# A change to a kernel

A Trainium2 kernel in raw Bass. Each change is traced through the code before it is run; then its result is given, and at the end why.

## The inputs

From the reference program:

~~~python
kernel_name = 'mk_metaformer_d1_conv_nhwc256_r2_9c6d52'
~~~

The reference program's inputs, by name, type and shape:

~~~text
x: float32 [1, 256, 64, 128]
L0_conv_protein_pair: float32 [1, 256, 256, 64]
L0_conv_compound_pair: float32 [1, 64, 64, 64]
L0_conv_z_mask: float32 [1, 256, 64, 1]
L0_conv_ln_w: float32 [128]
L0_conv_ln_b: float32 [128]
L0_conv_lnc_w: float32 [64]
L0_conv_lnc_b: float32 [64]
L0_conv_gate_w: float32 [128, 64]
L0_conv_gate_b: float32 [64]
L0_conv_lin_w: float32 [128, 64]
L0_conv_lin_b: float32 [64]
L0_conv_eg_w: float32 [128, 128]
L0_conv_eg_b: float32 [128]
L0_conv_as_w: float32 [64, 128]
L0_conv_as_b: float32 [128]
L0_ffn_Wr: float32 [128, 8]
L0_ffn_br: float32 [8]
L0_ffn_ln_g: float32 [8, 128]
L0_ffn_ln_b: float32 [8, 128]
L0_ffn_W1: float32 [8, 128, 512]
L0_ffn_b1: float32 [8, 512]
L0_ffn_W2: float32 [8, 512, 128]
L0_ffn_b2: float32 [8, 128]
~~~

## The kernel

This version passes the check below. Parts that the changes do not touch are left out, as marked.

~~~python
import numpy as np
import concourse.bass as bass
from concourse import mybir
from contextlib import ExitStack
f32 = mybir.dt.float32
bf16 = mybir.dt.bfloat16
ALU = mybir.AluOpType
ACT = mybir.ActivationFunctionType
AX = mybir.AxisListType
P = 128
NP, NC, E, C = 256, 64, 128, 64
IC = NP // P
TG = 4
GROUPS = IC * NC // TG
GH = GROUPS // IC
XB = 4
# ... lines 17 to 33 stand in the diff
BATCHES = ((0, 0, NC), (1, 0, SPLIT), (1, SPLIT, NC))
AHEAD = 7
BIG = 3.0e38
f16 = mybir.dt.float16
i32 = mybir.dt.int32
u32 = mybir.dt.uint32
def pipeline(eng, count, unroll, stages, depth=2, before=None, after=None):
    longest = max(max(lag) if isinstance(lag, tuple) else lag for lag, _ in stages)
    peel = -(-(longest + depth) // unroll)
    def step(n, u, top):
        for lag, stage in stages:
            if isinstance(lag, tuple):
                at_work = [not isinstance(n, int) or 0 <= n - l < top for l in lag]
                if any(at_work):
                    stage(n, u, at_work)
                continue
            if isinstance(n, int) and not 0 <= n - lag < top:
                continue
            stage(n - lag, (u - lag) % unroll)
    for n in range(peel * unroll):
        if before and n % unroll == 0:
            before(n)
        step(n, n % unroll, count)
    if after:
        assert after[0] >= count - 1
    with eng.Fori(peel, count // unroll) as t:
        if before:
            before(t * unroll)
        for u in range(unroll):
            step(t * unroll + u, u, count)
    if after and after[0] == count - 1:
        after[1]()
    for n in range(count, count + longest):
        if before and n % unroll == 0:
            before(n)
        step(n, n % unroll, count)
        if after and after[0] == n:
            after[1]()
def wait_reuse(eng, sem, n, depth, base=0):
    if isinstance(n, int) and n < depth:
        if base:
# ... lines 75 to 82 stand in the diff
        def sem(name):
            return ctx.enter_context(nc.semaphore(name))
        PPb = sb("PPb", [P, P, IC * C])
        AB = sb("AB", [P, IC, C, NC])
# ... lines 87 to 90 left out
        rows = sb("rows", [P, NC, ROW])
        xr = rows[:, :, :].rearrange("p j r -> p (j r)")[:, 0:XS * TG * E].rearrange("p (s t e) -> p s t e", s=XS, t=TG)
        work = sb("work", [P, 5632])
# ... lines 94 to 120 left out
        ident = Wr_ident[:, NE:]
# ... lines 122 to 131 left out
        xk = ABTf[:, 0:2048].rearrange("p (s t e) -> p s t e", s=4, t=TG)
# ... lines 133 to 168 stand in the diff
        W1s = flat[:, 8192:12288].rearrange("p (e h) -> p e h", e=NE)
        W2s = flat[:, 12288:16384].rearrange("p (e k d) -> p e k d", e=NE, k=HC)
        b1r = CPz[0:1, :, :].rearrange("p c j -> p (c j)")
        ABf = AB[:, :, :, :].rearrange("p h c j -> p (h c j)")
# ... lines 173 to 196 stand in the diff
            "w_loaded u_loaded v_setup p_setup t_setup cp_loaded cp_done "
# ... lines 198 to 200 left out
            "x1T_psum x1T_copied x1_kept logit_psum logit_done "
# ... lines 202 to 208 stand in the diff
        g_loaded = [sem(f"g_loaded{u}") for u in range(4)]
        pp_loaded = [sem(f"pp_loaded{u}") for u in range(IC)]
# ... lines 211 to 219 stand in the diff
        block = ctx.enter_context(nc.Block())
        x3 = x.rearrange("o (p h) j e -> (o h) p j e", p=P)
        g4 = g_dram.rearrange("p (n q) -> p n q", n=GROUPS)
        NW, NV = 8, 9
        out_rows = out.rearrange("o i j e -> (o i j) e")
        @block.sync
        def _(sp):
# ... lines 227 to 231 left out
            def load_x(n, u):
                wait_reuse(sp, s.x_normP, n, XS)
                wait_reuse(sp, s.x_normA, n, XS)
                sp.dma_start(xr[:, u, :, :].rearrange("p t e -> p (t e)"),
                             xg[bass.ds(n // GH, 1), :, bass.ds(n % GH, 1), :].rearrange("h p n q -> p (h n q)")).then_inc(x_loaded[u], 16)
# ... lines 237 to 239 left out
                if u % 4 == 0:
                    for q in range(2):
                        sp.dma_start(CPraw[q * C:(q + 1) * C, bass.ds(n * 2, 8), :],
# ... lines 243 to 249 stand in the diff
                        sp.wait_ge(g_stored[v], 16 * (GROUPS // 4))
                else:
                    sp.wait_ge(s.tail_done, 1)
                sp.wait_ge(s.blk_done, 8 * (h + 1))
                def load_gates(n, u):
                    wait_reuse(sp, s.x1_kept, n, 4, GH * h)
                    wait_reuse(sp, s.x1T_psum, n, 4, GH * h)
                    sp.dma_start(gr[:, u, :, :].rearrange("p t e -> p (t e)"),
                                 g4[:, bass.ds(n + GH * h, 1), :].rearrange("p a q -> p (a q)")).then_inc(g_loaded[u], 16)
                    sp.dma_start(xk[:, u, :, :].rearrange("p t e -> p (t e)"),
                                 xg[h:h + 1, :, bass.ds(n, 1), :].rearrange("h p n q -> p (h n q)")).then_inc(g_loaded[u], 16)
# ... lines 261 to 264 left out
            sp.dma_start(W1s, W1.rearrange("e d h -> d e h")).then_inc(fw_loaded, 16)
            sp.dma_start(W2s, W2.rearrange("e (k p) d -> p e k d", p=P)).then_inc(fw_loaded, 16)
            sp.dma_start(b1r, b1.rearrange("(o e) d -> o (e d)", o=1)).then_inc(fw_loaded, 16)
# ... lines 268 to 282 stand in the diff
            sp.wait_ge(s.tbl_done, 1)
# ... lines 284 to 304 stand in the diff
            pool.memset(allone[:, :], 1.0).then_inc(s.p_setup, 1)
            pool.memset(meanw[:, :], 1.0 / P).then_inc(s.p_setup, 1)
            pool.memset(run[:, :], 0.0).then_inc(s.p_setup, 1)
            pool.wait_ge(s.p_setup, 10)
            pool.affine_select(out=ident[:, :], in_=ident[:, :], compare_op=ALU.not_equal, fill=1.0,
                               base=0, pattern=[[-1, P]], channel_multiplier=1).then_inc(s.p_setup, 1)
            pool.tensor_copy(K8[:, :], K8i).then_inc(s.p_setup, 1)
            pool.tensor_copy(IG[:, :], IGi[:, :]).then_inc(s.p_setup, 1)
            pool.tensor_copy(tau[:, :], taui[:, :]).then_inc(s.p_setup, 1)
            pool.affine_select(out=tri[:, :], in_=tri[:, :], compare_op=ALU.is_ge, fill=0.0,
                               base=-1, pattern=[[1, P]], channel_multiplier=-1).then_inc(s.p_setup, 1)
# ... lines 316 to 336 left out
            for h in range(IC):
# ... lines 338 to 355 left out
                def scatter(j0, j1):
                    for j in range(j0, j1):
                        pool.indirect_dma_start(row_dram, bass.IndirectOffsetOnAxis(ap=idx[:, j:j + 1], axis=0),
                                                rows[:, j, :], None).then_inc(scattered, 16)
                if h == 0:
                    pipeline(pool, GH, 2, [((0, X1LAG), power)])
                    pool.wait_ge(s.tail, 12)
                    set_keep(0)
                else:
                    for g in range(AHEAD):
                        move_rows(g)
# ... lines 367 to 372 stand in the diff
                            move_rows(AHEAD + i // 2)
                        if i == GH:
                            pool.wait_ge(s.tail_done, 2)
                        if i >= GH:
# ... lines 377 to 410 stand in the diff
            row = lambda a: a.rearrange("(o n) -> o n", o=1)
            with nc.allow_non_contiguous_dma(reason="vectors of weights"):
# ... lines 413 to 430 left out
            def norm_x(n, u):
# ... lines 432 to 435 left out
                for t in (2, 3):
                    c = u % XB * TG + t
                    i = act.activation(zh[:, u % 2, t, :], xr[:, u, t, :], ACT.Identity, bias=xsh[:, v, c:c + 1],
                                       scale=xrs[:, v, c:c + 1])
# ... lines 440 to 465 left out
            for h in range(IC):
# ... lines 467 to 501 left out
                def weights(b):
                    _, j0, j1 = BATCHES[b]
# ... lines 504 to 511 left out
                if h:
# ... lines 513 to 518 left out
                    act.activation(gbT, ps[7][:, 0:2 * NE], ACT.Copy).then_inc(s.gb_kept, 1)
                    act.wait_ge(s.gb_kept, 1)
                    for e in range(NE):
                        a = act.activation(Am[:, e, :], ident[:, :], ACT.Identity, bias=gbT[:, NE + e:NE + e + 1], scale=gbT[:, e:e + 1])
                    a.then_inc(s.am_done, 1)
                weights(2 * h)
# ... lines 525 to 547 stand in the diff
            def stat_x(b):
# ... lines 549 to 618 left out
            for n in range(GROUPS + 2):
# ... lines 620 to 624 left out
                    dve.memset(CPz[:, :, :], 0.0).then_inc(s.v_setup, 1)
# ... lines 626 to 632 stand in the diff
            def choose(b):
                h, j0, j1 = BATCHES[b]
                nj, c = j1 - j0, choices[b]
                tails = [TAIL * b]
                def tail(i):
                    i.then_inc(s.tail, 1)
                    tails[0] += 1
                    dve.wait_ge(s.tail, tails[0])
                over = lambda a, shape: a.rearrange("p (t o) -> p t o", o=1).broadcast_to(shape)
# ... lines 642 to 649 left out
                for r in range(2):
# ... lines 651 to 654 left out
                    if r == 0:
                        tail(dve.tensor_tensor(c.oh, k8, bc(c.m12[:, S1, :]), ALU.is_equal))
                        tail(dve.scalar_tensor_tensor(L[:, j0:j1, :], c.oh, -BIG, L[:, j0:j1, :], ALU.mult, ALU.add))
                dve.tensor_tensor(c.m12[:, DL, :], c.m12[:, M2, :], c.m12[:, M1, :], ALU.subtract)
# ... lines 659 to 673 stand in the diff
                tail(dve.tensor_copy(tot[:, :], c.rank[:, :, nj - 1:nj].rearrange("p g o -> p (g o)")))
                dve.tensor_scalar(c.base, IG[:, :], float(CAP), -1.0, ALU.mult, ALU.add)
                sh, dv = (rows[:, j0:j1, q:q + 1].rearrange("p j o -> p (j o)") for q in (SH, RS))
                tail(dve.tensor_tensor(sh, sh, dv, ALU.mult))
                dve.tensor_tensor(c.base, c.base, run[:, :], ALU.add)
# ... lines 679 to 695 stand in the diff
            for h in range(IC):
# ... lines 697 to 734 left out
                def deviations(i, u, at_work):
# ... lines 736 to 739 left out
                    if at_work[1]:
                        at = bass.ds((i - X1LAG - 1) * TG, TG)
# ... lines 742 to 756 left out
                def gate_b(n, u4):
# ... lines 758 to 762 left out
                    dve.tensor_tensor(gr[:, u4, :, :], gr[:, u4, :, :], xk[:, u4, :, :], ALU.add).then_inc(s.x1_done, 1)
# ... lines 764 to 767 left out
            def step(i):
# ... lines 769 to 801 stand in the diff
                fs[0] += 1
# ... lines 803 to 812 left out
            for r in range(3):
                fstep(dve.tensor_copy(b2p[:, r, :], b2s))
                if r < 2:
# ... lines 816 to 847 stand in the diff
            pe.wait_ge(s.v_setup, 2)
# ... lines 849 to 871 left out
                i.then_inc(s.proj_done, 1)
# ... lines 873 to 881 stand in the diff
                        pe.wait_ge(s.blk_done, 8 * h)
# ... lines 883 to 944 left out
                    pe.wait_ge(s.gb_kept, 1)
# ... lines 946 to 952 stand in the diff
            for e in range(NE):
# ... lines 954 to 956 left out
                pe.matmul(ps[e % 4][:, :], mean16, b1r[:, e * H:(e + 1) * H], start=False, stop=True).then_inc(s.ft_setup, 1)
# ... lines 958 to 1011 stand in the diff
    nc = bacc.Bacc("TRN2", target_bir_lowering=False, num_devices=1)
    arrays, args = {}, []
    for name in INS:
# ... lines 1015 to 1026 stand in the diff
    + ["L0_ffn_" + n for n in "Wr br ln_g ln_b W1 b1 W2 b2".split()]
~~~

## The check

Each version is built for the chip and then run in the instruction-level simulator with its race detector on. The run must end, and the outputs must be finite and agree with the reference within bounds. A version can fail by a data race, a semaphore race, a deadlock, NaN or inf, wrong values, a read of memory that it has not written, or a refusal by the build. The simulator fills memory that was never written with NaN and refuses most reads of bytes that still belong to an earlier tile.

## Change 1, to the kernel above

~~~diff
--- before.py
+++ after.py
@@ -17,17 +17,21 @@
 XS = 16
 NE, D, H = 8, 128, 512
 HC = H // P
-NPAIR = NE * (NE - 1) // 2
+NL = NE - 1
+NG = 2 * NL
 N = NP * NC
 RB = 2
 TR = RB * P
 CAP = N + TR
 CT = CAP // TR
-RING = 4
-TILES = -(-((N + NPAIR * (TR - 1)) // TR) // RING) * RING
+RING = 10
+TP = -(-((N + NL * (TR - 1)) // TR) // RING) * RING
+ROWS = NL * CAP + TR
 SCALE = 16.0
 ROW = D + 8
-R1, RS, SH, WLO, WHI, TOK = range(D, D + 6)
+R1, RS, SH, WLO, WHI, TOK, POS = range(D, D + 7)
+XN = ROW
+ROW2 = ROW + D
 X1LAG = 4
 STEPS = GH + X1LAG
 SPLIT = 28
@@ -75,8 +79,28 @@
             eng.wait_ge(sem, base)
         return
     eng.wait_ge(sem, n + (base - depth + 1))
+def two_lists(eng, stages, before=None):
+    longest = max(lag for lag, _ in stages)
+    assert longest + 2 <= RING and TP % RING == 0
+    def fixed(t0, t1):
+        for t in range(t0, t1):
+            if before and t % RING == 0:
+                before(t)
+            for lag, stage in stages:
+                n = t - lag
+                if 0 <= n < 2 * TP:
+                    stage(n, n % RING, n // RING, n // TP)
+    fixed(0, RING)
+    for p in range(2):
+        with eng.Fori(p * TP // RING + 1, (p + 1) * TP // RING) as i:
+            if before:
+                before(i * RING)
+            for v in range(RING):
+                for lag, stage in stages:
+                    stage(i * RING + (v - lag), (v - lag) % RING, i + (v - lag) // RING, p)
+        fixed((p + 1) * TP, (p + 1) * TP + (longest if p else RING))
 def build(nc, x, pp, cp, z_mask, ln_w, ln_b, lnc_w, lnc_b, gate_w, gate_b, lin_w, lin_b, eg_w, eg_b,
-          as_w, as_b, Wr, br, ffn_g, ffn_b, W1, b1, W2, b2, pairs, out, g_dram, row_dram):
+          as_w, as_b, Wr, br, ffn_g, ffn_b, W1, b1, W2, b2, out, g_dram, row_dram, row2_dram):
     with ExitStack() as ctx:
         def sb(name, shape, dt=f32):
             return ctx.enter_context(nc.sbuf_tensor(name, shape, dt))
@@ -133,36 +157,35 @@
         L = work[:, 3072:3584].rearrange("p (j e) -> p j e", e=NE)
         M1, M2, S1, S2, DL, LT, PA, PB, PT, PID = range(10)
         idx = sb("idx", [P, NC], u32)
-        tot = sb("tot", [P, NPAIR], bf16)
-        run = sb("run", [P, NPAIR])
-        IG = sb("IG", [P, NPAIR])
-        IGi = work[:, 5568:5568 + NPAIR].bitcast(i32)
-        pairT = sb("pairT", [P, 2, NPAIR])
+        tot = sb("tot", [P, NG], bf16)
+        run = sb("run", [P, NG])
+        IG = sb("IG", [P, NG])
+        IGi = work[:, 5568:5568 + NG].bitcast(i32)
         tri = sb("tri", [P, P], bf16)
         allone = sb("allone", [P, P], bf16)
         meanw = sb("meanw", [P, P])
-        pad = work[:, 1536:1536 + RB * ROW].rearrange("p (b r) -> p b r", b=RB)
         tokid = sb("tokid", [P, IC, NC], i32)
         tau = sb("tau", [P, 1])
         taui = work[:, 5608:5609].bitcast(i32)
-        nti = work[:, 0:2 * NPAIR].bitcast(i32).rearrange("p (v g) -> p v g", v=2)
-        ntf = work[:, 64:64 + 8 * NPAIR].rearrange("p (v g) -> p v g", v=8)
+        nti = work[:, 0:2 * NG].bitcast(i32).rearrange("p (v g) -> p v g", v=2)
+        ntf = work[:, 64:64 + 8 * NG].rearrange("p (v g) -> p v g", v=8)
         Q = work[:, 320:328]
         gbM = sb("gbM", [2 * NE, 2 * NE])
-        TAIL, FSTEPS = 27, 16
-        first_row = work[0:1, 512:512 + P].bitcast(i32)
-        experts = work[0:1, 768:768 + 2 * P + 4].bitcast(i32).rearrange("p (n v) -> p n v", v=2)
+        TAIL, FSTEPS = 25, 16
+        EL = 4
+        first_row = work[0:1, 512:512 + 2 * TP].bitcast(i32)
+        experts = work[0:1, 768:768 + EL + 2 * TP + RING].bitcast(i32)
         class Choice:
             def __init__(self, space, nj, eqs, oh, rank, ohp, keep, m12, base):
                 def take(start, size):
                     return space[:, start:start + size]
                 self.eqs = take(eqs, NE * nj).rearrange("p (j e) -> p j e", e=NE)
                 self.oh = take(oh, NE * nj).rearrange("p (j e) -> p j e", e=NE)
-                self.rank = take(rank, NPAIR * nj).rearrange("p (g j) -> p g j", g=NPAIR)
-                self.ohp = take(ohp, NPAIR * nj // 2).bitcast(bf16).rearrange("p (g j) -> p g j", g=NPAIR)
-                self.keep = take(keep, NPAIR * nj // 2).bitcast(bf16).rearrange("p (g j) -> p g j", g=NPAIR)
+                self.rank = take(rank, NG * nj).rearrange("p (g j) -> p g j", g=NG)
+                self.ohp = take(ohp, NG * nj // 2).bitcast(bf16).rearrange("p (g j) -> p g j", g=NG)
+                self.keep = take(keep, NG * nj // 2).bitcast(bf16).rearrange("p (g j) -> p g j", g=NG)
                 self.m12 = take(m12, 10 * nj).rearrange("p (v j) -> p v j", v=10)
-                self.base = take(base, NPAIR)
+                self.base = take(base, NG)
         flat = PPb[:, :, :].rearrange("p a b -> p (a b)")
         W1h = flat[:, 0:4096].bitcast(f16).rearrange("p (e r h) -> p e r h", e=NE, r=2)
         W2h = flat[:, 4096:8192].bitcast(f16).rearrange("p (e r k d) -> p e r k d", e=NE, r=2, k=HC)
@@ -173,24 +196,25 @@
         b2s = ABf[0:1, 0:NE * D]
         b2p = ABf[0:1, 1024:2560].bitcast(bf16).rearrange("p (r n) -> p r n", r=3)
         b2K = ABf[:, 2560:3072].bitcast(bf16)
-        nk = NPAIR * SPLIT // 2
+        nk = NG * SPLIT // 2
         at = 4480 + 2 * NE * SPLIT
         choices = [Choice(work, NC, 0, 512, 1024, 2816, 3712, 4608, 5376),
                    Choice(ABf, SPLIT, 4480, 4480 + NE * SPLIT, at, at + 2 * nk, at + 3 * nk, at + 4 * nk, at + 4 * nk + 10 * SPLIT),
                    Choice(work, NC - SPLIT, 0, 512, 1024, 2816, 3712, 4608, 5376)]
-        at += 4 * nk + 10 * SPLIT + NPAIR
-        choices[2].keep = ABf[:, at:at + NPAIR * (NC - SPLIT) // 2].bitcast(bf16).rearrange("p (g j) -> p g j", g=NPAIR)
+        at += 4 * nk + 10 * SPLIT + NG
+        choices[2].keep = ABf[:, at:at + NG * (NC - SPLIT) // 2].bitcast(bf16).rearrange("p (g j) -> p g j", g=NG)
+        at += NG * (NC - SPLIT) // 2
+        pad = ABf[:, at:at + RB * ROW2].rearrange("p (b r) -> p b r", b=RB)
+        assert at + RB * ROW2 <= IC * C * NC
         gbn = ABf[0:2 * NE, 3072:3200]
         gbT = ABf[:, 3200:3216]
         Am = ABf[:, 3328:4352].rearrange("p (e m) -> p e m", e=NE)
         Hf = ABf[:, 0:2 * RB * H].rearrange("p (e q h) -> p e q h", e=2, q=2)
-        Hp = ABf[:, 4096:8192].bitcast(f16).rearrange("p (s r k t) -> p s r k t", s=4, r=2, k=HC)
+        Hp = rows[:, :, :].rearrange("p j r -> p (j r)")[:, 0:RING // 2 * 2 * H].bitcast(f16).rearrange(
+            "p (s r k t) -> p s r k t", s=RING // 2, r=2, k=HC)
         Bf = B[:, :, :].rearrange("p j c -> p (j c)")
-        Rw = Bf[:, 0:RING * RB * ROW].rearrange("p (s b r) -> p s b r", s=RING, b=RB)
-        xn = Bf[:, 1088:2112].rearrange("p (s b d) -> p s b d", s=RING, b=RB)
-        xTp = Bf[:, 2112:2624].bitcast(f16).rearrange("p (s r t) -> p s r t", s=2, r=2)
-        acc = Bf[:, 2624:3648].rearrange("p (s b d) -> p s b d", s=RING, b=RB)
-        token = Bf[:, 3648:3648 + RING * RB].bitcast(u32).rearrange("p (s b) -> p s b", s=RING)
+        xTp = Bf[:, 0:RING // 2 * TR].bitcast(f16).rearrange("p (s r t) -> p s r t", s=RING // 2, r=2)
+        Rw = flat[:, 8192:8192 + RING * RB * ROW2].rearrange("p (s b r) -> p s b r", s=RING, b=RB)
         mean16 = ABf[0:1, 4352:4480]
         ps = [ctx.enter_context(nc.psum_tensor(f"ps{i}", [P, 512], f32)) for i in range(8)]
         S = {n: sem(n) for n in (
@@ -202,7 +226,7 @@
             "rs_kept tail w_given rank_psum keep_set tail_done "
             "table Q_done tbl_psum cnt_done tbl_done pads_out pad_set "
             "gbM_step f_step ft_setup gb_kept am_done w1_high w2_high b3f_dma "
-            "norm_next token_next store_next token_kept xn_done xT_psum xT_hi xT_lo y_first y_done".split())}
+            "store_next xn_done xT_psum xT_hi xT_lo y_psum y_done".split())}
         s = type("S", (), S)
         x_loaded = [sem(f"x_loaded{u}") for u in range(XS)]
         g_stored = [sem(f"g_stored{u}") for u in range(4)]
@@ -211,9 +235,7 @@
         moved = [sem(f"moved{u}") for u in range(4)]
         scattered = sem("scattered")
         fw_loaded = sem("fw_loaded")
-        h_psum, h_done = ([sem(f"{name}{q}") for q in range(4)] for name in ("h_psum", "h_done"))
-        h_parts = [sem(f"h_parts{q}") for q in range(4)]
-        y_psum = [sem(f"y_psum{e}") for e in range(2)]
+        h_psum, h_done, h_parts = ([sem(f"{name}{q}") for q in range(2)] for name in ("h_psum", "h_done", "h_parts"))
         r_loaded = [sem(f"r_loaded{u}") for u in range(RING)]
         o_stored = [sem(f"o_stored{u}") for u in range(RING)]
         HB = (2, 3, 6, 7)
@@ -243,7 +265,6 @@
                                      cpv[:, bass.ds(n * 2, 8), :]).then_inc(s.cp_loaded, 16)
             for n in range(GROUPS):
                 load_x(n, n % XS)
-            sp.dma_start(pairT[:, :, :], pairs.rearrange("(o r) g -> o r g", o=1).broadcast_to([P, 2, NPAIR])).then_inc(s.cp_loaded, 16)
             for h in range(IC):
                 if h == 0:
                     for v in range(4):
@@ -268,15 +289,17 @@
             sp.dma_start(gbn[0:NE, :], ffn_g).then_inc(fw_loaded, 16)
             sp.dma_start(gbn[NE:, :], ffn_b).then_inc(fw_loaded, 16)
             sp.dma_start(b2s, b2.rearrange("(o e) d -> o (e d)", o=1)).then_inc(fw_loaded, 16)
-            sp.wait_ge(s.pad_set, 3)
-            sp.dma_start(row_dram[NPAIR * CAP:NPAIR * CAP + TR, :].rearrange("(p b) r -> p b r", b=RB), pad).then_inc(s.pads_out, 16)
+            sp.wait_ge(s.pad_set, 2)
+            lists = ((row_dram, ROW), (row2_dram, ROW2))
+            for rows_of, width in lists:
+                sp.dma_start(rows_of[NL * CAP:ROWS, :].rearrange("(p b) r -> p b r", b=RB), pad[:, :, 0:width]).then_inc(s.pads_out, 16)
             sp.wait_ge(s.cnt_done, 1)
-            with sp.Fori(0, NPAIR // 4) as quad:
-                _, counts = nc.values_load_multi_w_load_instructions(nti[0:1, 1, bass.ds(quad * 4, 4)], [mybir.EngineType.SP],
+            for v, (rows_of, width) in enumerate(lists):
+                _, counts = nc.values_load_multi_w_load_instructions(nti[0:1, 1, v * NL:(v + 1) * NL], [mybir.EngineType.SP],
                                                                      min_val=0, max_val=N)
-                for k in range(4):
-                    sp.dma_start(row_dram[bass.ds((quad * 4 + k) * CAP + counts[k], TR), :].rearrange("(p b) r -> p b r", b=RB),
-                                 pad).then_inc(s.pads_out, 16)
+                for g in range(NL):
+                    sp.dma_start(rows_of[bass.ds(counts[g] + g * CAP, TR), :].rearrange("(p b) r -> p b r", b=RB),
+                                 pad[:, :, 0:width]).then_inc(s.pads_out, 16)
             sp.wait_ge(s.f_step, FSTEPS)
             for r in range(3):
                 sp.dma_start(b2K[r:r + 1, :], b2p[:, r, :]).then_inc(s.b3f_dma, 16)
@@ -284,21 +307,23 @@
             for u in range(4):
                 sp.wait_ge(moved[u], 16 * NC // 4)
             sp.wait_ge(scattered, 16 * NC)
-            sp.wait_ge(s.pads_out, 16 * (NPAIR + 1))
-            def load_tile(n, u):
-                if not isinstance(n, int) or n >= RING:
-                    sp.wait_ge(s.y_done, n - (RING - 1))
-                    sp.wait_ge(s.token_kept, n - (RING - 1))
-                first = sp.value_load(first_row[:, bass.ds(n, 1)], min_val=0, max_val=NPAIR * CT)
-                sp.dma_start(Rw[:, u, :, :].rearrange("p b r -> p (b r)"),
-                             row_dram[bass.ds(first * TR, TR), :].rearrange("(p b) r -> p (b r)", b=RB)).then_inc(r_loaded[u], 16)
-            pipeline(sp, TILES, RING, [(0, load_tile)], depth=RING)
+            sp.wait_ge(s.pads_out, 16 * (NG + 2))
+            def load_tile(n, u, c, p):
+                if isinstance(n, int) and n == TP:
+                    for v in range(RING):
+                        sp.wait_ge(o_stored[v], 16 * RB * (TP // RING))
+                elif not isinstance(n, int) or n >= RING:
+                    sp.wait_ge(o_stored[u], c * (16 * RB))
+                first = sp.value_load(first_row[:, bass.ds(n, 1)], min_val=0, max_val=NL * CT)
+                rows_of, width = lists[p]
+                sp.dma_start(Rw[:, u, :, 0:width], rows_of[bass.ds(first * TR, TR), :].rearrange("(p b) r -> p b r", b=RB)).then_inc(r_loaded[u], 16)
+            two_lists(sp, [(0, load_tile)])
         @block.gpsimd
         def _(pool):
             pool.memset(half[:, :], -0.5).then_inc(s.p_setup, 1)
             pool.memset(ident[:, :], 0.0).then_inc(s.p_setup, 1)
             pool.iota(K8i[:, :], pattern=[[-1, NE]], base=NE, channel_multiplier=0).then_inc(s.p_setup, 1)
-            pool.iota(IGi[:, :], pattern=[[1, NPAIR]], base=0, channel_multiplier=0).then_inc(s.p_setup, 1)
+            pool.iota(IGi[:, :].rearrange("p (l g) -> p l g", l=2), pattern=[[0, 2], [1, NL]], base=0, channel_multiplier=0).then_inc(s.p_setup, 1)
             pool.iota(taui[:, :], pattern=[[0, 1]], base=0, channel_multiplier=1).then_inc(s.p_setup, 1)
             pool.iota(tokid[:, :, :], pattern=[[NC, IC], [1, NC]], base=0, channel_multiplier=IC * NC).then_inc(s.p_setup, 1)
             pool.memset(tri[:, :], 1.0).then_inc(s.p_setup, 1)
@@ -367,6 +392,9 @@
                     pool.wait_ge(s.blk_done, 16)
                     set_keep(1)
                     set_keep(2)
+                    pool.memset(pad[:, :, :], 0.0).then_inc(s.pad_set, 1)
+                    pool.wait_ge(s.pad_set, 1)
+                    pool.memset(pad[:, :, TOK:POS + 1].bitcast(i32), 1 << 20).then_inc(s.pad_set, 1)
                     for i in range(STEPS):
                         power(i, i % 2, [i < GH, i >= X1LAG])
                         if i % 2 == 0 and AHEAD + i // 2 < GH:
@@ -377,34 +405,22 @@
                             scatter(TG * (i - GH), TG * (i - GH + 1))
                     scatter(TG * X1LAG, SPLIT)
                     pool.wait_ge(s.tail_done, 3)
-                    pool.memset(pad[:, :, 0:TOK], 0.0).then_inc(s.pad_set, 1)
-                    pool.memset(pad[:, :, TOK + 1:], 0.0).then_inc(s.pad_set, 1)
-                    pool.memset(pad[:, :, TOK:TOK + 1].bitcast(i32), 1 << 20).then_inc(s.pad_set, 1)
                     scatter(SPLIT, NC)
             last_token = pool.to_reg(N - 1)
-            def norm_tile(n, u):
-                pool.wait_ge(r_loaded[u], (n // RING) * 16 + 16)
-                wait_reuse(pool, s.xT_psum, n, RING)
-                pool.sem_inc(s.norm_next, 1)
-                for b in range(RB):
-                    i = pool.tensor_scalar(xn[:, u, b, :], Rw[:, u, b, 0:D], Rw[:, u, b, RS:RS + 1], Rw[:, u, b, SH:SH + 1], ALU.mult, ALU.add)
-                i.then_inc(s.xn_done, 1)
-            def keep_token(n, u):
-                pool.wait_ge(r_loaded[u], (n // RING) * 16 + 16)
-                if not isinstance(n, int) or n >= RING:
-                    pool.wait_ge(o_stored[u], (n // RING) * 16 * RB)
-                pool.sem_inc(s.token_next, 1)
-                pool.tensor_copy(token[:, u, :], Rw[:, u, :, TOK:TOK + 1].rearrange("p b o -> p (b o)").bitcast(u32)).then_inc(s.token_kept, 1)
-            def store_tile(n, u):
-                pool.wait_ge(s.token_kept, n + 1)
+            last_row = pool.to_reg(ROWS - 1)
+            def store_tile(n, u, c, p):
                 pool.wait_ge(s.y_done, n + 1)
                 pool.sem_inc(s.store_next, 1)
                 for b in range(RB):
-                    pool.indirect_dma_start(out_rows, bass.IndirectOffsetOnAxis(ap=token[:, u, b:b + 1], axis=0),
-                                            acc[:, u, b, :], None, bounds_check=last_token, oob_is_err=False).then_inc(o_stored[u], 16)
-            pipeline(pool, TILES, RING, [(0, norm_tile), (2, keep_token), (3, store_tile)], depth=RING)
+                    if p == 0:
+                        pool.indirect_dma_start(row2_dram, bass.IndirectOffsetOnAxis(ap=Rw[:, u, b, POS:POS + 1].bitcast(u32), axis=0),
+                                                Rw[:, u, b, :], None, bounds_check=last_row, oob_is_err=False).then_inc(o_stored[u], 16)
+                    else:
+                        pool.indirect_dma_start(out_rows, bass.IndirectOffsetOnAxis(ap=Rw[:, u, b, TOK:TOK + 1].bitcast(u32), axis=0),
+                                                Rw[:, u, b, 0:D], None, bounds_check=last_token, oob_is_err=False).then_inc(o_stored[u], 16)
+            two_lists(pool, [(0, store_tile)])
             for u in range(RING):
-                pool.wait_ge(o_stored[u], 16 * RB * (TILES // RING))
+                pool.wait_ge(o_stored[u], 16 * RB * (2 * TP // RING))
         @block.scalar
         def _(act):
             col = lambda a: a.rearrange("(p o) -> p o", o=1)
@@ -525,23 +541,21 @@
             for e in range(NE):
                 act.wait_ge(s.ft_setup, e + 2)
                 act.activation(W1h[:, e, 0, :], ps[e % 4][:, :], ACT.Copy).then_inc(s.w1_high, 1)
-            def xT_high(n, u):
+            def xT_high(n, u, c, p):
                 act.wait_ge(s.xT_psum, n + 1)
-                if not isinstance(n, int) or n >= 2:
-                    act.wait_ge(h_psum[3], n - 1)
-                act.activation(xTp[:, u % 2, 0, :], ps[u % 2][:, 0:TR], ACT.Copy).then_inc(s.xT_hi, 1)
-            def gelus(n, u, e):
-                high = Hp[:, (2 * u + e) % 4, 0, :, :].rearrange("p k t -> p (k t)")
-                if not isinstance(n, int) or n >= 2:
-                    act.wait_ge(y_psum[e], n - 1)
+                act.activation(xTp[:, u % 5, 0, :], ps[u % 2][:, 0:TR], ACT.Copy).then_inc(s.xT_hi, 1)
+            def gelus(n, u, c, p):
+                high = Hp[:, u % 5, 0, :, :].rearrange("p k t -> p (k t)")
+                if not isinstance(n, int) or n >= 5:
+                    act.wait_ge(s.y_psum, n - 4)
                 for q in range(2):
-                    act.wait_ge(h_psum[2 * e + q], n + 1)
-                    if not isinstance(n, int) or n >= 1:
-                        act.wait_ge(h_parts[2 * e + q], n)
-                    full = ps[HB[2 * e + q]][:, :]
-                    act.activation(Hf[:, e, q, :], full, ACT.Gelu, scale=1.0 / SCALE)
-                    act.activation(high[:, q * H:(q + 1) * H], full, ACT.Gelu, scale=1.0 / SCALE).then_inc(h_done[2 * e + q], 1)
-            pipeline(act, TILES, RING, [(0, xT_high), (1, lambda n, u: gelus(n, u, 0)), (1, lambda n, u: gelus(n, u, 1))])
+                    act.wait_ge(h_psum[q], n + 1)
+                    if not isinstance(n, int) or n >= 2:
+                        act.wait_ge(h_parts[q], n - 1)
+                    full = ps[HB[2 * (u % 2) + q]][:, :]
+                    act.activation(Hf[:, u % 2, q, :], full, ACT.Gelu, scale=1.0 / SCALE)
+                    act.activation(high[:, q * H:(q + 1) * H], full, ACT.Gelu, scale=1.0 / SCALE).then_inc(h_done[q], 1)
+            two_lists(act, [(0, xT_high), (2, gelus)])
         @block.vector
         def _(dve):
             dve.memset(asz[:, :, :], 0.0).then_inc(s.v_setup, 1)
@@ -626,7 +640,7 @@
                 if n >= 2:
                     ab_x(n - 2)
             dve.wait_ge(s.v_setup, 6)
-            dve.wait_ge(s.cp_loaded, 16 * (2 * GROUPS // 4 + 1))
+            dve.wait_ge(s.cp_loaded, 16 * (2 * GROUPS // 4))
             for q in range(2):
                 lo, hi = q * C, (q + 1) * C
                 dve.tensor_copy(CPz[lo:hi, q::2, :], CPraw[lo:hi, :, q::2].rearrange("k j c -> k c j")).then_inc(s.cp_done, 1)
@@ -659,15 +673,15 @@
                 dve.tensor_tensor(c.m12[:, PA, :], c.m12[:, S1, :], c.m12[:, S2, :], ALU.max)
                 dve.tensor_tensor(c.m12[:, PB, :], c.m12[:, S1, :], c.m12[:, S2, :], ALU.min)
                 tail(dve.tensor_tensor(c.m12[:, LT, :], c.m12[:, S1, :], c.m12[:, S2, :], ALU.is_gt))
-                dve.tensor_scalar(c.m12[:, PT, :], c.m12[:, PA, :], -0.5, 1.5, ALU.mult, ALU.add)
+                dve.tensor_scalar(c.m12[:, PT, :], c.m12[:, PA, :], -1.0, float(NE), ALU.mult, ALU.add)
+                dve.tensor_scalar(c.m12[:, PID, :], c.m12[:, PB, :], -1.0, float(NE - 1), ALU.mult, ALU.add)
                 tail(dve.tensor_scalar(c.m12[:, LT, :], c.m12[:, LT, :], -2.0, 1.0, ALU.mult, ALU.add))
-                dve.tensor_tensor(c.m12[:, PT, :], c.m12[:, PT, :], c.m12[:, PA, :], ALU.mult)
                 tail(dve.tensor_tensor(c.m12[:, DL, :], c.m12[:, DL, :], c.m12[:, LT, :], ALU.mult))
-                tail(dve.tensor_tensor(c.m12[:, PID, :], c.m12[:, PT, :], c.m12[:, PB, :], ALU.subtract))
-                tail(dve.tensor_scalar(c.m12[:, PID, :], c.m12[:, PID, :], float(NPAIR - 1), None, ALU.add))
-                gj = [P, NPAIR, nj]
-                tail(dve.tensor_tensor(c.ohp, c.m12[:, PID, :].rearrange("p (o j) -> p o j", o=1).broadcast_to(gj),
-                                       over(IG[:, :], gj), ALU.is_equal))
+                gj, lj = [P, NG, nj], [P, NL, nj]
+                for v, group in ((0, PT), (1, PID)):
+                    i = dve.tensor_tensor(c.ohp[:, v * NL:(v + 1) * NL, :], c.m12[:, group, :].rearrange("p (o j) -> p o j", o=1).broadcast_to(lj),
+                                          over(IG[:, v * NL:(v + 1) * NL], lj), ALU.is_equal)
+                tail(i)
                 dve.wait_ge(s.keep_set, 2 * b + 2)
                 fl = lambda a: a.rearrange("p g j -> p (g j)")
                 tail(dve.tensor_tensor_scan(fl(c.rank), fl(c.keep), fl(c.ohp), 0.0, ALU.mult, ALU.add))
@@ -679,17 +693,21 @@
                 tail(dve.tensor_scalar(sh, sh, -1.0, 1.0, ALU.mult, ALU.add))
                 dve.wait_ge(s.rank_psum, b + 1)
                 if h == 0:
-                    dve.memset(rows[:, :, TOK + 1:], 0.0)
+                    dve.memset(rows[:, :, POS + 1:], 0.0)
                 dve.tensor_copy(rows[:, j0:j1, TOK:TOK + 1].rearrange("p j o -> p (j o)").bitcast(i32), tokid[:, h, j0:j1])
-                dve.tensor_tensor(run[:, :], run[:, :], ps[7][:, 64:64 + NPAIR], ALU.add)
-                tail(dve.tensor_tensor(c.base, c.base, ps[7][:, 0:NPAIR], ALU.add))
+                dve.tensor_tensor(run[:, :], run[:, :], ps[7][:, 64:64 + NG], ALU.add)
+                tail(dve.tensor_tensor(c.base, c.base, ps[7][:, 0:NG], ALU.add))
+                if b == len(BATCHES) - 1:
+                    dve.tensor_copy(nti[:, 1, :], run[:, :]).then_inc(s.cnt_done, 1)
                 tail(dve.tensor_tensor(c.rank, c.rank, over(c.base, gj), ALU.add))
                 tail(dve.tensor_tensor(c.rank, c.rank, c.ohp, ALU.mult))
-                tail(dve.tensor_reduce(c.m12[:, PT, :], c.rank.rearrange("p g j -> p j g"), AX.X, ALU.add))
+                dve.tensor_reduce(c.m12[:, PT, :], c.rank[:, 0:NL, :].rearrange("p g j -> p j g"), AX.X, ALU.add)
+                tail(dve.tensor_reduce(c.m12[:, PID, :], c.rank[:, NL:, :].rearrange("p g j -> p j g"), AX.X, ALU.add))
                 if h:
                     for u in range(4):
                         dve.wait_ge(moved[u], 16 * NC // 4)
-                tail(dve.tensor_copy(idx[:, j0:j1], c.m12[:, PT, :]))
+                dve.tensor_copy(idx[:, j0:j1], c.m12[:, PT, :])
+                tail(dve.tensor_copy(rows[:, j0:j1, POS:POS + 1].rearrange("p j o -> p (j o)").bitcast(u32), c.m12[:, PID, :]))
                 assert tails[0] == TAIL * (b + 1), tails
                 dve.wait_ge(s.w_given, b + 1)
                 dve.tensor_scalar(rows[:, j0:j1, WLO:WHI + 1], rows[:, j0:j1, WLO:WHI + 1], 1.0 / SCALE, None, ALU.mult).then_inc(s.tail_done, 1)
@@ -769,33 +787,31 @@
                 i.then_inc(s.table, 1)
                 steps[0] += 1
                 dve.wait_ge(s.table, steps[0])
-            NT_, ENDS, ONES, CMP, TMP, OHG, T2 = range(7)
-            dve.tensor_copy(nti[:, 1, :], run[:, :]).then_inc(s.cnt_done, 1)
-            dve.memset(ntf[:, ONES, :], 1.0)
+            NT_, ENDS, KEEP, CMP, TMP = range(5)
+            by_list = lambda a: a.rearrange("p (l g) -> p l g", l=2)
+            dve.memset(ntf[:, KEEP, :], 1.0)
             step(dve.tensor_scalar(ntf[:, NT_, :], run[:, :], float(TR - 1), None, ALU.add))
+            dve.memset(ntf[:, KEEP, NL:NL + 1], 0.0)
             step(dve.tensor_copy(nti[:, 0, :], ntf[:, NT_, :]))
             step(dve.tensor_scalar(nti[:, 0, :], nti[:, 0, :], TR.bit_length() - 1, None, ALU.arith_shift_right))
             step(dve.tensor_copy(ntf[:, NT_, :], nti[:, 0, :]))
-            step(dve.tensor_tensor_scan(ntf[:, ENDS, :], ntf[:, ONES, :], ntf[:, NT_, :], 0.0, ALU.mult, ALU.add))
-            q = lambda k: Q[:, k:k + 1]
+            step(dve.tensor_tensor_scan(ntf[:, ENDS, :], ntf[:, KEEP, :], ntf[:, NT_, :], 0.0, ALU.mult, ALU.add))
+            dve.memset(experts, 0)
             step(dve.tensor_scalar(ntf[:, CMP, :], ntf[:, ENDS, :], tau[:, :], None, ALU.is_le))
             step(dve.tensor_tensor(ntf[:, TMP, :], ntf[:, CMP, :], ntf[:, ENDS, :], ALU.mult))
-            dve.tensor_reduce(q(3), ntf[:, CMP, :], AX.X, ALU.add)
-            step(dve.tensor_reduce(q(4), ntf[:, TMP, :], AX.X, ALU.max))
-            dve.tensor_scalar(ntf[:, OHG, :], IG[:, :], q(3), None, ALU.is_equal)
-            step(dve.tensor_scalar(q(0), q(3), float(CT), None, ALU.mult))
-            dve.tensor_tensor(ntf[:, TMP, :], ntf[:, OHG, :], pairT[:, 0, :], ALU.mult)
-            dve.tensor_tensor(ntf[:, T2, :], ntf[:, OHG, :], pairT[:, 1, :], ALU.mult)
-            step(dve.tensor_tensor(q(0), q(0), tau[:, :], ALU.add))
-            dve.tensor_reduce(q(1), ntf[:, TMP, :], AX.X, ALU.add)
-            dve.tensor_reduce(q(2), ntf[:, T2, :], AX.X, ALU.add)
-            step(dve.tensor_tensor(q(0), q(0), q(4), ALU.subtract))
-            step(dve.tensor_scalar(q(0), q(0), float(NPAIR * CT), None, ALU.min))
+            dve.tensor_reduce(Q[:, 4:6], by_list(ntf[:, CMP, :]), AX.X, ALU.add)
+            step(dve.tensor_reduce(Q[:, 6:8], by_list(ntf[:, TMP, :]), AX.X, ALU.max))
+            step(dve.tensor_scalar(Q[:, 0:2], Q[:, 4:6], float(CT), tau[:, :], ALU.mult, ALU.add))
+            for v in range(2):
+                dve.tensor_scalar(Q[:, 2 + v:3 + v], Q[:, 4 + v:5 + v], float(v), float(NE - 1), ALU.add, ALU.min)
+            step(dve.tensor_tensor(Q[:, 0:2], Q[:, 0:2], Q[:, 6:8], ALU.subtract))
+            step(dve.tensor_scalar(Q[:, 0:2], Q[:, 0:2], float(NL * CT), None, ALU.min))
             dve.sem_inc(s.Q_done, 1)
             dve.wait_ge(s.tbl_psum, 1)
-            dve.memset(experts[:, 0:2, :], 0)
-            dve.tensor_copy(first_row, ps[6][0:1, 0:P])
-            dve.tensor_copy(experts[:, 2:, :], ps[6][0:1, P:3 * P].rearrange("p (v n) -> p n v", v=2)).then_inc(s.tbl_done, 1)
+            for table, at in ((first_row, 0), (experts[:, EL:EL + 2 * TP], 2 * P)):
+                i = dve.tensor_copy(table.rearrange("p (l n) -> p l n", l=2),
+                                    ps[6][0:1, at:at + 2 * P].rearrange("p (l n) -> p l n", l=2)[:, :, 0:TP])
+            i.then_inc(s.tbl_done, 1)
             fs = [0]
             def fstep(i):
                 i.then_inc(s.f_step, 1)
@@ -816,32 +832,34 @@
                     fstep(dve.tensor_tensor(b2s, b2s, b2p[:, r, :], ALU.subtract))
             fstep(dve.memset(b2K, 0.0))
             assert fs[0] == FSTEPS, fs
-            def xT_low(n, u):
+            def norm(n, u, c, p):
+                if p == 0:
+                    dve.wait_ge(r_loaded[u], c * 16 + 16)
+                    for b in range(RB):
+                        i = dve.tensor_scalar(Rw[:, u, b, XN:], Rw[:, u, b, 0:D], Rw[:, u, b, RS:RS + 1], Rw[:, u, b, SH:SH + 1],
+                                              ALU.mult, ALU.add)
+                    i.then_inc(s.xn_done, 1)
+            def xT_low(n, u, c, p):
                 dve.wait_ge(s.xT_hi, n + 1)
-                dve.tensor_tensor(xTp[:, u % 2, 1, :], ps[u % 2][:, 0:TR], xTp[:, u % 2, 0, :], ALU.subtract).then_inc(s.xT_lo, 1)
-            def low(n, u, e):
-                high, rest = (Hp[:, (2 * u + e) % 4, r, :, :].rearrange("p k t -> p (k t)") for r in range(2))
-                if not isinstance(n, int) or n >= 2:
-                    dve.wait_ge(y_psum[e], n - 1)
+                dve.tensor_tensor(xTp[:, u % 5, 1, :], ps[u % 2][:, 0:TR], xTp[:, u % 5, 0, :], ALU.subtract).then_inc(s.xT_lo, 1)
+            def low(n, u, c, p):
+                high, rest = (Hp[:, u % 5, r, :, :].rearrange("p k t -> p (k t)") for r in range(2))
+                if not isinstance(n, int) or n >= 5:
+                    dve.wait_ge(s.y_psum, n - 4)
                 for q in range(2):
                     part = slice(q * H, (q + 1) * H)
-                    dve.wait_ge(h_done[2 * e + q], n + 1)
-                    dve.tensor_tensor(rest[:, part], Hf[:, e, q, :], high[:, part], ALU.subtract).then_inc(h_parts[2 * e + q], 1)
-            def mix(n, u, e):
-                dve.wait_ge(y_psum[e], n + 1)
-                if e == 0:
-                    if not isinstance(n, int) or n >= RING:
-                        dve.wait_ge(o_stored[u], (n // RING) * 16 * RB)
-                else:
-                    dve.wait_ge(s.y_first, n + 1)
+                    dve.wait_ge(h_done[q], n + 1)
+                    dve.tensor_tensor(rest[:, part], Hf[:, u % 2, q, :], high[:, part], ALU.subtract).then_inc(h_parts[q], 1)
+            def mix(n, u, c, p):
+                dve.wait_ge(s.y_psum, n + 1)
+                if p:
+                    dve.wait_ge(r_loaded[u], c * 16 + 16)
+                share = WHI if p else WLO
                 for b in range(RB):
-                    i = dve.scalar_tensor_tensor(acc[:, u, b, :], ps[4 + e][:, b * D:(b + 1) * D], Rw[:, u, b, WLO + e:WLO + e + 1],
-                                                 Rw[:, u, b, 0:D] if e == 0 else acc[:, u, b, :], ALU.mult, ALU.add)
-                i.then_inc(s.y_done if e else s.y_first, 1)
-            def part(f, e):
-                return lambda n, u: f(n, u, e)
-            pipeline(dve, TILES, RING, [(0, xT_low), (1, part(low, 0)), (2, part(mix, 0)),
-                                     (1, part(low, 1)), (2, part(mix, 1))], depth=4)
+                    i = dve.scalar_tensor_tensor(Rw[:, u, b, 0:D], ps[4 + u % 2][:, b * D:(b + 1) * D], Rw[:, u, b, share:share + 1],
+                                                 Rw[:, u, b, 0:D], ALU.mult, ALU.add)
+                i.then_inc(s.y_done, 1)
+            two_lists(dve, [(0, norm), (1, xT_low), (3, low), (5, mix)])
         @block.tensor
         def _(pe):
             pe.wait_ge(s.p_setup, 15)
@@ -873,9 +891,9 @@
             pipeline(pe, GROUPS, 4, [(0, zT_x), (1, proj)])
             pe.wait_ge(s.ab_done, GROUPS)
             def ranks(b):
-                pe.wait_ge(s.tail, TAIL * b + 20)
-                pe.matmul(ps[7][:, 0:NPAIR], tri[:, :], tot[:, :], start=True, stop=True)
-                pe.matmul(ps[7][:, 64:64 + NPAIR], allone[:, :], tot[:, :], start=True, stop=True).then_inc(s.rank_psum, 1)
+                pe.wait_ge(s.tail, TAIL * b + 18)
+                pe.matmul(ps[7][:, 0:NG], tri[:, :], tot[:, :], start=True, stop=True)
+                pe.matmul(ps[7][:, 64:64 + NG], allone[:, :], tot[:, :], start=True, stop=True).then_inc(s.rank_psum, 1)
             for h in range(IC):
                 for m in range(C // 2 // 4):
                     if h:
@@ -946,7 +964,7 @@
                 if h:
                     ranks(2)
             pe.wait_ge(s.Q_done, 1)
-            for k in range(3):
+            for k in range(4):
                 i = pe.matmul(ps[6][0:1, k * P:(k + 1) * P], Q[:, k:k + 1], ident[:, :], start=True, stop=True)
             i.then_inc(s.tbl_psum, 1)
             pe.wait_ge(s.am_done, 1)
@@ -958,54 +976,53 @@
             pe.wait_ge(s.f_step, FSTEPS)
             pe.wait_ge(s.b3f_dma, 48)
             pe.wait_ge(s.tbl_done, 1)
-            def xT(n, u):
-                pe.wait_ge(s.xn_done, n + 1)
+            def xT(n, u, c, p):
+                if p:
+                    pe.wait_ge(r_loaded[u], c * 16 + 16)
+                else:
+                    pe.wait_ge(s.xn_done, n + 1)
                 wait_reuse(pe, s.xT_lo, n, 2)
                 for b in range(RB):
-                    i = pe.transpose(ps[u % 2][:, b * P:(b + 1) * P], xn[:, u, b, :], ident[:, :])
+                    i = pe.transpose(ps[u % 2][:, b * P:(b + 1) * P], Rw[:, u, b, XN:], ident[:, :])
                 i.then_inc(s.xT_psum, 1)
             chosen = []
-            def load_experts(n):
+            def load_experts(t):
                 _, chosen[:] = nc.values_load_multi_w_load_instructions(
-                    experts[:, bass.ds(n, RING + 2), :].rearrange("p n v -> p (n v)"), [mybir.EngineType.PE],
-                    min_val=0, max_val=NE - 1,
-                    skip_runtime_bounds_check_because="each is an expert of the pairs' table, or the zero before them")
-            def up(n, u, e):
-                x_ = chosen[((u + 1) % RING + 1) * 2 + e]
+                    experts[:, bass.ds(t, RING + EL)], [mybir.EngineType.PE], min_val=0, max_val=NE - 1,
+                    skip_runtime_bounds_check_because="each is an expert of a list's table, or the zero before and behind them")
+            def up(n, u, c, p):
+                x_ = chosen[(u + 2) % RING + EL - 2]
                 pe.wait_ge(s.xT_lo, n + 1)
                 w = lambda r, k: W1h[:, bass.ds(x_, 1), r, k * P:(k + 1) * P].rearrange("p a m -> p (a m)")
                 for k in range(HC):
-                    q = 2 * e + k // 2
-                    if k % 2 == 0 and (not isinstance(n, int) or n >= 1):
-                        pe.wait_ge(h_done[q], n)
-                    o = ps[HB[q]][:, k % 2 * TR:(k % 2 + 1) * TR]
-                    pe.matmul(o, w(0, k), xTp[:, u % 2, 0, :], start=True, stop=False)
-                    pe.matmul(o, w(0, k), xTp[:, u % 2, 1, :], start=False, stop=False)
-                    i = pe.matmul(o, w(1, k), xTp[:, u % 2, 0, :], start=False, stop=True)
+                    q = k // 2
+                    if k % 2 == 0 and (not isinstance(n, int) or n >= 2):
+                        pe.wait_ge(h_done[q], n - 1)
+                    o = ps[HB[2 * (u % 2) + q]][:, k % 2 * TR:(k % 2 + 1) * TR]
+                    pe.matmul(o, w(0, k), xTp[:, u % 5, 0, :], start=True, stop=False)
+                    pe.matmul(o, w(0, k), xTp[:, u % 5, 1, :], start=False, stop=False)
+                    i = pe.matmul(o, w(1, k), xTp[:, u % 5, 0, :], start=False, stop=True)
                     if k % 2:
                         i.then_inc(h_psum[q], 1)
-            def down(n, u, e):
-                hs = (2 * u + e) % 4
-                x_ = chosen[(u + 2) % RING * 2 + e]
-                if not isinstance(n, int) or n >= 1:
-                    pe.wait_ge(s.y_first if e == 0 else s.y_done, n)
-                o = lambda b: ps[4 + e][:, b * D:(b + 1) * D]
+            def down(n, u, c, p):
+                x_ = chosen[(u + 4) % RING + EL - 4]
+                if not isinstance(n, int) or n >= 2:
+                    pe.wait_ge(s.y_done, n - 1)
+                o = lambda b: ps[4 + u % 2][:, b * D:(b + 1) * D]
                 w = lambda r, k: W2h[:, bass.ds(x_, 1), r, k, :].rearrange("p a d -> p (a d)")
-                hk = lambda r, k, b: Hp[:, hs, r, k, b * P:(b + 1) * P]
-                pe.matmul(ps[4 + e][:, 0:RB * D], allone[:, :],
+                hk = lambda r, k, b: Hp[:, u % 5, r, k, b * P:(b + 1) * P]
+                pe.matmul(ps[4 + u % 2][:, 0:RB * D], allone[:, :],
                           b2K[:, bass.ds(x_ * D, D)].rearrange("p (b d) -> p b d", b=1).broadcast_to([P, RB, D]), start=True, stop=False)
                 for k in range(HC):
                     if k % 2 == 0:
-                        pe.wait_ge(h_parts[2 * e + k // 2], n + 1)
+                        pe.wait_ge(h_parts[k // 2], n + 1)
                     for b in range(RB):
                         pe.matmul(o(b), hk(0, k, b), w(0, k), start=False, stop=False)
                         pe.matmul(o(b), hk(1, k, b), w(0, k), start=False, stop=False)
                     for b in range(RB):
                         i = pe.matmul(o(b), hk(0, k, b), w(1, k), start=False, stop=(k == HC - 1 and b == RB - 1))
-                i.then_inc(y_psum[e], 1)
-            def part(f, e):
-                return lambda n, u: f(n, u, e)
-            pipeline(pe, TILES, RING, [(0, xT), (1, part(up, 0)), (2, part(down, 0)), (1, part(up, 1)), (2, part(down, 1))], before=load_experts)
+                i.then_inc(s.y_psum, 1)
+            two_lists(pe, [(0, xT), (2, up), (4, down)], before=load_experts)
 def kernel(**inputs):
     import concourse.bacc as bacc
     from concourse.bass_utils import run_bass_kernel_spmd as run
@@ -1015,12 +1032,11 @@
         a = np.ascontiguousarray(inputs[name])
         arrays["in_" + name] = a
         args.append(nc.dram_tensor("in_" + name, a.shape, f32, kind="ExternalInput").ap())
-    arrays["pairs"] = np.array([(a, b) for a in range(NE) for b in range(a + 1, NE)], np.float32).T.copy()
-    args.append(nc.dram_tensor("pairs", (2, NPAIR), f32, kind="ExternalInput").ap())
     out = nc.dram_tensor("out", (1, NP, NC, E), f32, kind="ExternalOutput").ap()
     g_dram = nc.dram_tensor("g_dram", (P, IC * NC * E), f32, kind="Internal").ap()
-    row_dram = nc.dram_tensor("row_dram", (NPAIR * CAP + TR, ROW), f32, kind="Internal").ap()
-    build(nc, *args, out, g_dram, row_dram)
+    row_dram = nc.dram_tensor("row_dram", (ROWS, ROW), f32, kind="Internal").ap()
+    row2_dram = nc.dram_tensor("row2_dram", (ROWS, ROW2), f32, kind="Internal").ap()
+    build(nc, *args, out, g_dram, row_dram, row2_dram)
     r = run(nc, [arrays], core_ids=[0])
     return r.results[0]["out"]
 INS = ["x"] + ["L0_conv_" + n for n in "protein_pair compound_pair z_mask ln_w ln_b lnc_w lnc_b gate_w gate_b lin_w lin_b eg_w eg_b as_w as_b".split()] \
~~~

### Trace

1. Inventory, in diff order.
   - Constants: pairs (NPAIR=28) give way to two lists of NL=7 groups, NG=14. RING goes 4→10. TP, ROWS, POS, XN and ROW2 are new.
   - New driver `two_lists`, and `build` gains `row2_dram`.
   - `tot/run/IG` shrink. `pad` moves to ABf, `first_row/experts` grow in work, TAIL=25, EL=4.
   - `Hp` moves to rows, `Rw` to flat, and `xTp` within Bf. `xn`, `acc` and `token` disappear.
   - Semaphores: `token_kept` and `y_first` go, `y_psum` becomes a single one, `h_*` have two each, `r_loaded/o_stored` ten each.
   - SP: pads for both lists, new `load_tile`. Pool: iota, pad memsets, `store_tile` into row2 or out.
   - ACT, DVE and PE tile stages are rewritten. `choose` and the tile table change. Host arrays change.

2. Constants. CAP=16384+256=16640, CT=65. TP: (16384+7*255)//256=70, rounded up to a multiple of 10 gives 70. ROWS=116736, ROW=136, ROW2=264. The 70 tiles cover the worst rounding of seven groups.

3. `choose`. K8 is 8-e, so PT=8-PA is the lower expert (0..6) and PID=7-PB is the higher one minus 1 (0..6), matching `IG` 0..6 twice. Before `ranks` the tails drop by two (two PID tails removed), 20→18. Behind it four stay four (add, mult, reduce, copy), so 27→25 agrees with TAIL. POS (column 134) is written from PID, and the memset keeps column 135. Every column of a row still has a writer. The early `nti` copy writes work 14..27, where `choices[2].eqs` lies. The readers of eqs are not printed, and nothing printed reads it at that point.

4. Space and aliases. With nk=196, `choices[1]` ends at 6006, `choices[2].keep` at 6258, `pad` at 6786, under 8192. `Rw` is 8192..13472 in flat, over W1s/W2s, whose last readers are in left-out lines. SP loads tiles only after f_step, tbl_done and pads_out. `Hp` takes 5120 columns of rows, reached only after `scattered` is full through r_loaded. `xTp` takes 1280 columns of Bf. These fit.

5. Table. KEEP is 0 at column 7, so the scan restarts for list 2. A tile past the end gets CMP=7, hence first = min(455+..., 455), the pad tile, and expert 7. Four matmuls fill exactly 512 columns of ps[6]. `experts` has 154 entries, and the largest load is at t=140, reading 140..153. For `up` at tile 12, t=14 and the base is 10; tile 12 is entry 16, offset 6, and the code gives (2+2)%10+2=6. `down` of tile 12 has t=16 and offset 6, and the code gives (2+4)%10=6. Both agree.

6. Pads. Both tail blocks plus 7 per list make 16 DMAs, matching `16 * (NG + 2)`. Rows up to 6*16640+16384+256 are inside ROWS. The pad's POS is 1<<20, above ROWS-1, so its scatter is dropped. Every row2 row that list 2 reads comes from a list 1 scatter or a pad.

7. First trips of `two_lists`. `fixed(0,10)`: tile 0 loads with no wait. DVE `norm(0)` waits r_loaded[0]≥16 and raises xn_done to 1. PE `xT(0)` follows, ACT `xT_high(0)`, DVE `xT_low(0)` at t=1, PE `up(0)` at t=2, ACT `gelus(0)` at t=2, DVE `low(0)` at t=3, PE `down(0)` at t=4, DVE `mix(0)` at t=5, then the Pool store. A possible circle here: PE at t=4 issues `xT(4)` first, waiting xn_done≥5 and xT_lo≥3. DVE gives xn_done=5 at t=4 and xT_lo=3 at t=3, before `mix(0)` at t=5. No circle.

8. Middle trip, tile 25 (u=5, c=2). SP waits o_stored[5]≥64, met by tiles 5 and 15 with two DMAs each. Tile 15 needs `mix(15)` at DVE t=20, and `norm(25)` is only at t=25. Ten slots against lag 5 leave room, and the data written into slot 5 is free.

9. The change of list. The first Fori runs i=1..6 (t=10..69), then `fixed(70, 80)`. Nothing drains the pipelines: at t=70 PE takes its stages in the order `(0, xT), (2, up), (4, down)`, so `xT(70)` stands ahead of `up(68)` and `down(66)`. For p=1 it executes `pe.wait_ge(r_loaded[u], c * 16 + 16)`, that is r_loaded[0]≥128. Tiles 0,10,...,60 have given 7*16=112. Who brings the last 16?

10. SP `load_tile(70)` does. Its branch `n == TP` first runs `for v in range(RING): sp.wait_ge(o_stored[v], 16 * RB * (TP // RING))`, 224 for every v. o_stored[8] and o_stored[9] reach 224 only when tiles 68 and 69 are stored (7 tiles per slot, 32 each). The Pool store of tile 69 waits y_done≥70, raised by DVE `mix(69)`, which waits y_psum≥70, raised by PE `down(69)` at t=73. That is behind `xT(70)` in PE's own stream. The circle: PE `xT(70)` → SP load 70 → store 69 → `mix(69)` → PE `down(69)` → behind `xT(70)`.

11. Can another increment open it? r_loaded[0] is raised only by SP tile loads. o_stored is raised only by `store_tile`, which needs y_done. y_done comes only from `mix`. PE runs its stream in program order, and the reordering that the Trainium skill's TensorE page allows is pulling LDWEIGHTS ahead; it does not carry a later matmul past a semaphore wait. PE cannot have issued `up(68)`, as its step is t=70 behind the wait; `down(66)` also has not gone. Even o_stored[6] is short.

12. DVE shows the same circle independently: at t=71 `xT_low(70)` waits xT_hi≥71, which needs PE `xT(70)`, and `mix(69)` is at t=74. ACT `xT_high(70)` at t=70 waits xT_psum≥71 ahead of `gelus(68)`. Three engines stand in the new list while the old list's last tiles are unfinished. Does `fixed` skip the new stages? Its only test is `0 <= n < 2 * TP`, with 2*TP=140, so tile 70 is not held back.

13. Weighing. The row2 layout, counts and table agree as traced. The aliases of `Rw` over the weight staging and of `nti` over eqs rest on unseen lines and are only possible faults. The circle at tile 70 is independent of data and timing: the table always has TP tiles per list. The forecast is that the kernel processes most of list 1, then stops for ever with SP waiting on o_stored and PE on r_loaded[0].

Verdict before the run: it deadlocks (chance of passing: 3 in 100).

### Result

The version deadlocked.

~~~text
DeadlockException: Deadlock detected!
simulate(): machine quiescent with 7 timeline(s) still parked — deadlock:
  Core 0: PL waits for DVE, DVE waits for ACT, ACT waits for PE, PE waits for SP, SP waits for PL.
  The program has branches, so an instruction said to be still to come may never run.
  Core 0: PL is stuck at I-2255 (EventSemaphore, just before kernel.py:416): y_done (Sem170) is 66 and must be >= 67. DVE I-7102 (TensorScalarPtr, kernel.py:859) would add 1, but comes 5 instructions after I-7094, where DVE is stuck; 23 more instructions would add to it.
  Core 0: DVE is stuck at I-7094 (TensorTensor, kernel.py:844): xT_hi (Sem167) is 70 and must be >= 71. ACT I-4056 (Activation, kernel.py:546) would add 1, but ACT is stuck at it; 19 more instructions would add to it.
  Core 0: ACT is stuck at I-4056 (Activation, kernel.py:546): xT_psum (Sem166) is 70 and must be >= 71. PE I-11211 (Matmult, kernel.py:986) would add 1, but comes 2 instructions after I-11209, where PE is stuck; 19 more instructions would add to it.
  Core 0: PE is stuck at I-11209 (EventSemaphore, just before kernel.py:986): r_loaded0 (Sem209) is 112 and must be >= 128. SP I-1050 (DMACopy, kernel.py:319) would add 16, but comes 6 instructions after I-1033, where SP is stuck; 1 more instruction would add to it.
  Core 0: SP is stuck at I-1033 (EventSemaphore, just before kernel.py:317): o_stored6 (Sem225) is 192 and must be >= 224. PL I-2256 (DMACopy, kernel.py:416) adds 16 on each pass of its loop, and PL is stuck in that loop at I-2255; 5 more instructions would add to it.
~~~

## Trying a fix

Steps 9 to 12 found this circle. SP lacks 32 of 224 on `o_stored6`; PE holds `r_loaded0` at 112 of 128 in `xT(70)`. `two_lists` must issue each engine's remaining stages of tiles below TP before any stage of tile 70; SP's waits protect `row2_dram` and stay.

~~~diff
--- before.py
+++ after.py
@@ -83,5 +83,5 @@
     longest = max(lag for lag, _ in stages)
     assert longest + 2 <= RING and TP % RING == 0
-    def fixed(t0, t1):
+    def fixed(t0, t1, lo, hi):
         for t in range(t0, t1):
             if before and t % RING == 0:
@@ -89,7 +89,7 @@
             for lag, stage in stages:
                 n = t - lag
-                if 0 <= n < 2 * TP:
+                if lo <= n < hi:
                     stage(n, n % RING, n // RING, n // TP)
-    fixed(0, RING)
+    fixed(0, RING, 0, TP)
     for p in range(2):
         with eng.Fori(p * TP // RING + 1, (p + 1) * TP // RING) as i:
@@ -99,5 +99,7 @@
                 for lag, stage in stages:
                     stage(i * RING + (v - lag), (v - lag) % RING, i + (v - lag) // RING, p)
-        fixed((p + 1) * TP, (p + 1) * TP + (longest if p else RING))
+        fixed((p + 1) * TP, (p + 1) * TP + longest, p * TP, (p + 1) * TP)
+        if p == 0:
+            fixed(TP, TP + RING, TP, 2 * TP)
 def build(nc, x, pp, cp, z_mask, ln_w, ln_b, lnc_w, lnc_b, gate_w, gate_b, lin_w, lin_b, eg_w, eg_b,
           as_w, as_b, Wr, br, ffn_g, ffn_b, W1, b1, W2, b2, out, g_dram, row_dram, row2_dram):
~~~

PE now issues `down(69)` and DVE `mix(69)` before tile 70, so all ten `o_stored` counts can reach 224. Each tile still runs once per stage. Both boundary passes call `before(70)`, whose window holds the right experts, and the second `Fori` starts at t=80 with no old tile left. The remaining risk is a fault in list 2 that the stop hid: its row layout, the scatter through POS, or the numbers. Chance of passing: 80 in 100.

The patched version passed the check.

The patched version passed, so the simulated run also bears out list 2 as a whole: its loads, both scatters and the outputs. No part of the patch was run alone, and nothing was run on a chip. It cures the fault: each engine issues list 1's last stages first, and SP's waits are untouched. It gives up no overlap of the two lists' tiles, because SP's waits hold the first load of list 2 until all of list 1 is stored.

## Why change 1 failed

The deciding rule comes from the code and the message: an increment cannot open a wait when its issuing depends on instructions behind that wait in the same stream. Before the change there was one list, and `load_tile` waited only for tile n-4, whose stages every engine had already issued.

The Trainium skill's TensorE page keeps matmuls in program order. A chip would therefore hang as well; not run there.

The trace in hindsight. The forecast was right. Steps 9 to 12 decided it. Step 10 closed the circle through tile 69, a genuine later need; the wait that actually stopped SP was for tile 66, which step 11 noted.

Step 1 is false in "`first_row/experts` grow in work" as far as `experts` goes: `first_row` grows from 128 to 140 entries, but `experts` shrinks from 2*128+4 = 260 to 4+140+10 = 154. Nothing in the verdict rests on it.

Step 3 is false in "Behind it four stay four (add, mult, reduce, copy)": after the `tot` copy seven tails follow, before and after the change, and 18+7=25 does match `TAIL`.

Step 3's claim that every row column has a writer rested partly on left-out lines. The doubts in steps 3, 4 and 13 about `Rw` over the weight staging and `nti` over `eqs` are settled for the check: the patched version keeps both layouts and passed.

To carry over. When a software pipeline is carried across two phases and the second phase's first load waits for the first phase to be fully stored, check on every engine that no stage that depends on that load is issued ahead of an old stage that those stores still need.
